# A change to a kernel

A Trainium2 kernel in raw Bass. Each change is traced through the code before it is run; then its result is given, and at the end why.

## The inputs

From the reference program:

~~~python
kernel_name = 'mk_xattn_ffn_d1_seqx_r8_21a750'
~~~

The reference program's inputs, by name, type and shape:

~~~text
x: float32 [16, 128, 256]
ctx_2048: float32 [16, 128, 256]
L0_xattn_Wq: float32 [256, 256]
L0_xattn_Wk: float32 [64, 256]
L0_xattn_Wv: float32 [64, 256]
L0_xattn_Wfc: float32 [256, 256]
L0_xattn_bfc: float32 [256]
L0_ffn_w_router: float32 [256, 16]
L0_ffn_we1: float32 [16, 256, 128]
L0_ffn_we3: float32 [16, 256, 128]
L0_ffn_we2: float32 [16, 128, 256]
L0_ffn_ws1: float32 [256, 512]
L0_ffn_ws3: float32 [256, 512]
L0_ffn_ws2: float32 [512, 256]
~~~

## The kernel

This version passes the check below. Parts that the changes do not touch are left out, as marked.

~~~python
import concourse.bass as bass
from concourse import mybir
from contextlib import ExitStack
P = 128
D = 256
KC = D // P
NB = 16
S = 128
T = NB * S
HD = 8
GROUPS, GH = 8, 4
HEADS = GROUPS * GH
# ... lines 13 to 19 stand in the diff
NC = T // CH
CT = CH // P
E = 16
TOP = 4
SHARED = 4
UNITS = SHARED + E
# ... lines 26 to 43 stand in the diff
    def weight_view(w):
        return w.rearrange("(k p) n -> p k n", p=P)
    with ExitStack() as ctx:
        def sb(name, shape, dt, where=ctx):
            return where.enter_context(nc.sbuf_tensor(name, shape, dt))
        def sem(name):
            return ctx.enter_context(nc.semaphore(name))
        ident = sb("ident", [P, P], f32)
        xres = sb("xres", [P, NB, D], f32)
        stats = sb("stats", [P, NB, 6], f32)
        mv = sb("mv", [P, NB, 2], f32)
        rstd = sb("rstd", [P, NB], f32)
        var = sb("var", [P, NB], f32)
        root = sb("root", [P, NB], f32)
        newton = sb("newton", [P, NB], f32)
        wr_raw = sb("wr_raw", [P, KC, E], f32)
        wr_hi = sb("wr_hi", [P, KC, E], f32r)
        wr_lo = sb("wr_lo", [P, KC, E], f32r)
        raw = [sb(f"raw{i}", [P, WU], f32) for i in range(2)]
        Wu = [sb(f"W{u}", [P, 2, WU], f32r) for u in range(EARLY)]
# ... lines 64 to 83 stand in the diff
            mx = [sb(f"mx{i}", [P, QUADS, HALVES, GH], f32, att) for i in range(STACKS)]
            mrow = [sb(f"mrow{i}", [HEADS, P], f32r, att) for i in range(STACKS)]
            rden = sb("rden", [P, HEADS // 2], f32, att)
            osum = sb("osum", [P, HEADS // 2, HD], f32, att)
            O = sb("O", [P, D], f32, att)
            OT = sb("OT", [P, KC, P], f32, att)
        ex = ExitStack()
        with ex:
# ... lines 92 to 100 left out
            with router:
# ... lines 102 to 105 left out
                tie = sb("tie", [P, NB, E], f32, router)
                rank = [sb("rank", [P, NB, E], f32, router), lg]
                top8 = sb("top8", [P, NB, 8], f32, router)
                cw = sb("cw", [P, NB, 2, E], f32, router)
                one = sb("one", [P, NB, 1], f32, router)
            Wu += [sb(f"W{u}", [P, 2, WU], f32r, ex) for u in range(UNITS - LATE, UNITS)]
        ysb = [raw[m][:, 0:CH] for m in range(KC)]
# ... lines 113 to 123 stand in the diff
        psH, psG, psC, psY = [psH0, psH1], [psG0, psG1], [psC0, psC1], [psY0, psY1]
        cwT_banks = [psC1, psY0, psY1, psC0]
        x_in = [sem(f"x_in{c}") for c in range(NC)]
        ctx_in = [sem(f"ctx_in{c}") for c in range(NC)]
        wq_in, wk_in, wv_in, wfc_in, bias_in, wr_in = (sem(n) for n in (
# ... lines 129 to 140 stand in the diff
        s_psum, max_made, maxT_psum, row_made = sem("s_psum"), sem("max_made"), sem("maxT_psum"), sem("row_made")
        row_in = [sem(f"row_in{i}") for i in range(STACKS)]
        st_psum, phi_made, p32_made, plo_made = sem("st_psum"), sem("phi_made"), sem("p32_made"), sem("plo_made")
        pv_done, o_read, half_made = sem("pv_done"), sem("o_read"), sem("half_made")
        oT_psum, oT_made, fc_done, x1_made = sem("oT_psum"), sem("oT_made"), sem("fc_done"), sem("x1_made")
        w_hi, w_lo, wr_cut = sem("w_hi"), sem("w_lo"), sem("wr_cut")
        x2_psum, x2_hi_made, x2_lo_made = sem("x2_psum"), sem("x2_hi_made"), sem("x2_lo_made")
        logits, shifted, exps, cw_made = sem("logits"), sem("shifted"), sem("exps"), sem("cw_made")
        cwT_psum, cwT_made, sel_zero, sel_made = sem("cwT_psum"), sem("cwT_made"), sem("sel_zero"), sem("sel_made")
        up_done, gate_done, silu_done, prod_done = sem("up_done"), sem("gate_done"), sem("silu_done"), sem("prod_done")
        ghi_made, glo_made, down_done = sem("ghi_made"), sem("glo_made"), sem("down_done")
        y_made, yT_psum, final, stored = sem("y_made"), sem("yT_psum"), sem("final"), sem("stored")
        class Steps:
            def __init__(self, eng, s):
                self.eng, self.s, self.n = eng, s, 0
            def link(self, ins):
                ins.then_inc(self.s, 1)
                self.n = self.n + 1
                self.eng.wait_ge(self.s, self.n)
        def known(v):
            return isinstance(v, int)
        def wait(eng, s, v):
            if not known(v) or v > 0:
# ... lines 164 to 184 stand in the diff
        @block.sync
        def _(sp):
# ... lines 187 to 246 stand in the diff
            sp.wait_ge(stored, 16 * NC)
        @block.scalar
        def _(act):
            act.dma_start(wk[:], weight_view(WkT)).then_inc(wk_in, 16)
            act.dma_start(cT[:, :, 0:CH], ctx_t[:, :, 0:CH]).then_inc(ctx_in[0], 16)
            act.dma_start(wv[:], weight_view(WvT)).then_inc(wv_in, 16)
            act.dma_start(wq[:], weight_view(WqT)).then_inc(wq_in, 16)
            for c in range(1, NC):
                act.dma_start(cT[:, :, c * CH:(c + 1) * CH], ctx_t[:, :, c * CH:(c + 1) * CH]).then_inc(ctx_in[c], 16)
# ... lines 256 to 278 stand in the diff
                    wait(act, pv_done, n - PR + 1)
                    act.activation(phi[r][:], psST[p % 2][:], ACT.Exp, scale=SCALE).then_inc(phi_made, 1)
                    wait(act, plo_made, n - PR + 1)
# ... lines 282 to 288 stand in the diff
                for k in range(KC):
                    act.activation(x2hi[:, k, c * CH:(c + 1) * CH], (psH, psG)[c % 2][k][:], ACT.Copy)\
                       .then_inc(x2_hi_made, 1)
            act.wait_ge(shifted, 1)
            act.activation(pr[:], lg[:], ACT.Exp).then_inc(exps, 1)
            for c in range(NC):
                act.wait_ge(cwT_psum, c + 1)
                act.activation(cwT[:, c * CH:(c + 1) * CH], cwT_banks[c][0:2 * E, :], ACT.Copy).then_inc(cwT_made, 1)
            def act_y(c):
                act.wait_ge(down_done, UNITS * (c + 1))
                wait(act, yT_psum, c)
                for m in range(KC):
                    act.activation(ysb[m], psY[m][:], ACT.Copy).then_inc(y_made, 1)
            def act_chunk(c):
                for u in range(UNITS):
                    n = UNITS * c + u
                    act.wait_ge(up_done, n + 1)
                    wait(act, glo_made, n - 1)
                    act.activation(h[u % 2][:], psH[u % 2][:], ACT.Silu).then_inc(silu_done, 1)
                    act.wait_ge(prod_done, n + 1)
                    wait(act, down_done, g_slot_used(n, u))
                    act.activation(ghi[u % GR][:], h[u % 2][:], ACT.Copy).then_inc(ghi_made, 1)
# ... lines 311 to 317 left out
        def _(pool):
            pool.memset(ident[:], 0.0).then_inc(ident_zero, 1)
            pool.wait_ge(ident_zero, 1)
            pool.affine_select(out=ident[:], in_=ident[:], compare_op=ALU.not_equal, fill=1.0, base=0,
                               pattern=[[-1, P]], channel_multiplier=1).then_inc(ident_made, 1)
            def load_raw(u):
                wait(pool, w_lo, u - 1)
                pool.dma_start(raw[u % 2][:], W[u]).then_inc(raw_in[u % 2], 16)
            def cut_lo(u):
                pool.wait_ge(w_hi, u + 1)
                pool.tensor_tensor(Wu[u][:, 1, :], raw[u % 2][:], Wu[u][:, 0, :].bitcast(f32), ALU.subtract)\
                    .then_inc(w_lo, 1)
                if u + 2 < UNITS:
# ... lines 331 to 342 stand in the diff
            for c in range(NC):
                pool.wait_ge(xn_made, CT * (c + 1))
                here = xres[:, c * CT:(c + 1) * CT, :]
                pool.tensor_tensor(here, here, bias[:].unsqueeze(1).broadcast_to([P, CT, D]), ALU.add)\
# ... lines 347 to 353 stand in the diff
            batches(pool, pool_batch)
            pool.wait_ge(x1_made, NB)
            pool.memset(sel[:].bitcast(f32), 0.0).then_inc(sel_zero, 1)
            for part in range(2):
                pool.wait_ge(sel_zero, part + 1)
                pool.affine_select(out=sel[:], in_=sel[:].bitcast(f32), compare_op=ALU.not_equal, fill=1.0,
                                   base=-E * part, pattern=[[-1, E], [0, P]], channel_multiplier=1)\
                    .then_inc(sel_zero if part == 0 else sel_made, 1)
            for u in range(EARLY, UNITS):
                cut_lo(u)
# ... lines 364 to 425 stand in the diff
                    wait(dve, maxT_psum, b - STACKS + 1)
                dve.tensor_reduce(mx[slot][:, :, g // GH, g % GH], psS[g % 2][:].rearrange("p (q t) -> p q t", q=QUADS),
                                  AX, ALU.max).then_inc(max_made, 1)
# ... lines 429 to 434 stand in the diff
                dve.reciprocal(rden[:], psO[:, :, 3 * HD])
                dve.tensor_reduce(osum[:], psO[:, :, 0:3 * HD].rearrange("p h (s d) -> p h d s", s=3), AX, ALU.add)\
                   .then_inc(o_read, 1)
                dve.wait_ge(o_read, 2 * b + half + 1)
                if half == 0:
                    wait(dve, oT_psum, b)
                dve.tensor_tensor(O[:, half * P:(half + 1) * P].rearrange("p (h d) -> p h d", d=HD), osum[:],
                                  rden[:].unsqueeze(2).broadcast_to([P, HEADS // 2, HD]), ALU.mult)\
                   .then_inc(half_made, 1)
            def residual(b):
                dve.wait_ge(fc_done, b + 1)
                here = xres[:, bass.ds(b, 1), :].rearrange("p b d -> p (b d)")
                dve.tensor_tensor(here, psM[:, D:2 * D], here, ALU.add).then_inc(x1_made, 1)
# ... lines 448 to 466 stand in the diff
            residual(NB - 1)
            steps.link(dve.tensor_copy(newton[:], rstd[:]))
# ... lines 469 to 475 stand in the diff
                        wait(dve, x2_psum, c)
                    normed(xn2[:, t, :], c * CT + t).then_inc(xn_made, 1)
                if c == 0:
                    dve.wait_ge(wr_in, 16)
                    steps.link(dve.tensor_copy(wr_hi[:], wr_raw[:]))
                    dve.tensor_tensor(wr_lo[:], wr_raw[:], wr_hi[:].bitcast(f32), ALU.subtract).then_inc(wr_cut, 1)
                for k in range(KC):
                    dve.wait_ge(x2_hi_made, KC * c + k + 1)
                    here = slice(c * CH, (c + 1) * CH)
                    dve.tensor_tensor(x2lo[:, k, here], (psH, psG)[c % 2][k][:], x2hi[:, k, here].bitcast(f32),
                                      ALU.subtract).then_inc(x2_lo_made, 1)
# ... lines 487 to 490 left out
            dve.tensor_tensor(lg[:], lps, one[:].broadcast_to(per_expert), ALU.subtract).then_inc(shifted, 1)
# ... lines 492 to 502 left out
            src = tie
            for i in range(4):
# ... lines 505 to 507 left out
                src = dst
# ... lines 509 to 517 left out
            dve.tensor_tensor(cw[:, :, 1, :].bitcast(f32r), lg[:], cw[:, :, 0, :], ALU.subtract).then_inc(cw_made, 1)
            def add_y(c):
                dve.wait_ge(yT_psum, c + 1)
                for i in range(2):
                    here = xres[:, bass.ds(c * CT + 2 * i, 2), :].rearrange("p b d -> p (b d)")
                    dve.tensor_tensor(here, psC[i][:], here, ALU.add).then_inc(final, 1)
            def dve_unit(n, u):
# ... lines 525 to 530 left out
                else:
                    steps.link(dve.tensor_tensor(hu, hu, psG[u % 2][:], ALU.mult))
                    dve.tensor_tensor(hu, hu, weights, ALU.mult).then_inc(prod_done, 1)
                dve.wait_ge(ghi_made, n + 1)
                wait(dve, down_done, g_slot_used(n, u))
                dve.tensor_tensor(glo[u % GR][:], hu, ghi[u % GR][:].bitcast(f32), ALU.subtract).then_inc(glo_made, 1)
            for u in range(UNITS):
                dve_unit(u, u)
                if EARLY + u < UNITS:
                    if EARLY + u >= UNITS - LATE:
                        dve.wait_ge(cwT_psum, NC)
                    cut_hi(EARLY + u)
            base = steps.n
            with dve.Fori(1, NC) as c:
                steps.n = base + E * (c - 1)
                for u in range(UNITS):
                    dve_unit(UNITS * c + u, u)
                    if u == 3:
                        add_y(c - 1)
            add_y(NC - 1)
# ... lines 551 to 566 stand in the diff
                for t in range(CT):
                    for k in range(KC):
# ... lines 569 to 595 stand in the diff
                pe.transpose(psM[0:HEADS, 0:P], mx[slot][:].rearrange("p q h j -> p (q h j)"), ident[:]).then_inc(maxT_psum, 1)
            def scores_T(b, p, slot, turn):
                wait(pe, p32_made, PAIRS * b + p - 1)
                if p == 0:
                    pe.wait_ge(row_in[slot], 16 * (turn + 1))
                for i in range(2):
                    g = 2 * p + i
                    half = g // QUADS
# ... lines 604 to 611 stand in the diff
                pe.wait_ge(plo_made, PAIRS * b + p + 1)
                for i in range(2 * GH):
                    g = 2 * p + i // GH
                    v = V3[:, bass.ds(b, 1), g, 0:3 * HD + 1].rearrange("p b d -> p (b d)")
                    to = psO[:, (p % 2) * 2 * GH + i, 0:3 * HD + 1]
                    mm(to, phi[r][:, i * S:(i + 1) * S], v, start=True, stop=False)
                    ins = mm(to, plo[r][:, i * S:(i + 1) * S], v, start=False, stop=True)
                ins.then_inc(pv_done, 1)
            def transpose_O(b):
                pe.wait_ge(half_made, 2 * (b + 1))
                pe.wait_ge(row_made, min(b + 3, NB) if known(b) else b + 3)
                wait(pe, x1_made, b)
                for k in range(KC):
                    ins = pe.transpose(psM[:, k * P:(k + 1) * P], O[:, k * P:(k + 1) * P], ident[:])
                ins.then_inc(oT_psum, 1)
            def project(b):
                pe.wait_ge(oT_made, b + 1)
                for k in range(KC):
# ... lines 630 to 662 stand in the diff
                wait(pe, x2_lo_made, KC * (c - 1))
                for t in range(CT):
                    pe.wait_ge(xn_made, NB + c * CT + t + 1)
# ... lines 666 to 670 left out
            for c in range(NC):
                pe.wait_ge(x2_lo_made, KC * (c + 1))
                for b in range(c * CT, (c + 1) * CT):
                    to = psC[0][:, b * E:(b + 1) * E]
# ... lines 675 to 680 left out
            def cut_products(to, w, col, c):
                i = 0
                for k in range(KC):
                    at = w[:, 0, col + k * P:col + (k + 1) * P], w[:, 1, col + k * P:col + (k + 1) * P]
# ... lines 685 to 688 left out
            def up(c, u):
                n = UNITS * c + u
                pe.wait_ge(w_lo, u + 1)
                wait(pe, silu_done, n - 1)
                cut_products(psH[u % 2][:], Wu[u], 0, c).then_inc(up_done, 1)
                wait(pe, prod_done, n - 1)
# ... lines 695 to 700 left out
            def down(c, u):
                if u == 0:
                    wait(pe, y_made, KC * c)
                pe.wait_ge(glo_made, UNITS * c + u + 1)
                for m in range(KC):
                    at = 2 * D + m * P
# ... lines 707 to 734 left out
            def weights_T():
# ... lines 736 to 741 left out
                pe.wait_ge(cwT_made, NC)
# ... lines 743 to 748 left out
def kernel(x, ctx_2048, L0_xattn_Wq, L0_xattn_Wk, L0_xattn_Wv, L0_xattn_Wfc, L0_xattn_bfc, L0_ffn_w_router,
# ... lines 750 to 755 left out
    def columns(w):
        return np.stack([w[:, u * P:(u + 1) * P] for u in range(SHARED)])
    a = {k: np.asarray(v) for k, v in dict(
        x=x, ctx=ctx_2048, Wq=L0_xattn_Wq, Wk=L0_xattn_Wk, Wv=L0_xattn_Wv, Wfc=L0_xattn_Wfc, bfc=L0_xattn_bfc,
        wr=L0_ffn_w_router, we1=L0_ffn_we1, we3=L0_ffn_we3, we2=L0_ffn_we2, ws1=L0_ffn_ws1, ws3=L0_ffn_ws3,
        ws2=L0_ffn_ws2).items()}
    wq = a["Wq"].reshape(HALVES, QUADS, GH, HD, D).transpose(0, 2, 1, 3, 4).reshape(D, D)
# ... lines 763 to 769 stand in the diff
    }
    nc = bacc.Bacc("TRN2", target_bir_lowering=False, num_devices=1)
    args, given = {}, {}
    for name, v in arrays.items():
        v = np.ascontiguousarray(v)
# ... lines 775 to 780 left out
~~~

## The check

Each version is built for the chip and then run in the instruction-level simulator with its race detector on. The run must end, and the outputs must be finite and agree with the reference within bounds. A version can fail by a data race, a semaphore race, a deadlock, NaN or inf, wrong values, a read of memory that it has not written, or a refusal by the build. The simulator fills memory that was never written with NaN and refuses most reads of bytes that still belong to an earlier tile. The race detector takes semaphore waits and drains, with what follows from them, as order. Queue order serves between TensorE's matmuls and transposes, except in the row-tile case below; on another engine it does not order a compute instruction's write after an earlier compute instruction's read, whatever the distance. It also counts as data races, when nothing orders them, two engines on one PSUM bank and 32-partition quadrant, reads included; two matmuls from different row tiles of one tiling mode into one bank and quadrant; and two Pool instructions in which different Q7 cores both read or both write the same 16 partitions, the cores being counted from each operand's start partition. A wait on an engine's compute instruction covers its earlier compute instructions. Most reads of SBUF or PSUM bytes last written under another tensor's name are refused, padding included.

## Change 1, to the kernel above

~~~diff
--- before.py
+++ after.py
@@ -13,7 +13,8 @@
 QUADS = 4
 HALVES = GROUPS // QUADS
 PARTS = 3
-ROWS = PARTS * HD
+GROUP_ROWS = QUADS * HD
+ROWS = PARTS * GROUP_ROWS
 SCALE = 1.0 / HD ** 0.5
 EPS = 1e-5
 CH = 512
@@ -26,18 +27,17 @@
 WU = 3 * D
 EARLY = 6
 QCOLS = HALVES * GH * S
-STACKS = 3
-PR = 3
+STACKS = 4
 PAIRS = GROUPS // 2
+PR = PAIRS
+QR = 2
 VW = 32
 GR = 3
 LATE = 2
-KROWS = HALVES * QUADS * HD
 def build(nc, x, ctxT, WqT, WkT, WvT, WfcT, bfc, wr, W, out):
     f32, f32r, f16, bf16 = mybir.dt.float32, mybir.dt.float32r, mybir.dt.float16, mybir.dt.bfloat16
     ALU, ACT, AX = mybir.AluOpType, mybir.ActivationFunctionType, mybir.AxisListType.X
-    q_dram = nc.dram_tensor("q_scratch", [PARTS, NB, QUADS * HD, QCOLS], f32, kind="Internal").ap()
-    k_dram = nc.dram_tensor("k_scratch", [PARTS, NB, QUADS * HD, HALVES * S], f32, kind="Internal").ap()
+    q_dram = nc.dram_tensor("q_scratch", [ROWS, HALVES * GH, T], f32, kind="Internal").ap()
     x_t = x.rearrange("(b p) d -> p b d", p=P)
     out_t = out.rearrange("(b p) d -> p b d", p=P)
     ctx_t = ctxT.rearrange("(k p) t -> p k t", p=P)
@@ -64,20 +64,22 @@
         att = ExitStack()
         with att:
             wq = sb("wq", [P, KC, D], f32, att)
-            wk = sb("wk", [P, KC, KROWS], f32, att)
+            wk = sb("wk", [P, KC, HALVES * ROWS], f32, att)
             wv = sb("wv", [P, KC, GROUPS * HD], f32, att)
             wfc = sb("wfc", [P, KC, D], f32, att)
             bias = sb("bias", [P, D], f32, att)
             cT = sb("cT", [P, KC, T], f32, att)
             xn = sb("xn", [P, CT, D], f32, att)
             xT = sb("xT", [P, KC, CH], f32, att)
-            qhl = [sb(f"qhl{c}", [P, HALVES, 2, CH], f32r, att) for c in range(NC)]
-            khl = [sb(f"khl{c}", [KROWS, 2, CH], f32r, att) for c in range(NC)]
+            qhl = [sb(f"qhl{c}", [P, HALVES, 2, CH], f32r, att) for c in range(QR)]
+            kst = sb("kst", [P, HALVES, T], f32r, att)
+            minus_hi = sb("minus_hi", [P, 1], f32, att)
+            in_part = sb("in_part", [P, PARTS, QUADS], f32, att)
+            own = sb("own", [P, QUADS], f32, att)
             vres = sb("vres", [P, CT, GROUPS, HD], f32, att)
             V3 = sb("V3", [P, NB, GROUPS, VW], bf16, att)
             qs = [sb(f"qs{i}", [P, QCOLS], f32r, att) for i in range(STACKS)]
             ks = [sb(f"ks{i}", [P, QUADS, HALVES, S], f32r, att) for i in range(STACKS)]
-            zeros = sb("zeros", [QUADS, QCOLS], f32, att)
             p32 = [sb(f"p32_{i}", [P, 2 * GH * S], f32, att) for i in range(PR)]
             phi = [sb(f"phi_{i}", [P, 2 * GH * S], f16, att) for i in range(PR)]
             plo = [sb(f"plo_{i}", [P, 2 * GH * S], f16, att) for i in range(PR)]
@@ -113,11 +115,11 @@
         def banks(shapes):
             with ExitStack() as here:
                 return [here.enter_context(nc.psum_tensor(name, shape, f32)) for name, shape in shapes]
-        psT, psK, psV, *psQ = banks([("psT", [P, KC, CH]), ("psK", [KROWS, CH]), ("psV", [P, 2 * CT, GROUPS * HD]),
+        psT, psK, psV, *psQ = banks([("psT", [P, KC, CH]), ("psK", [ROWS, CH]), ("psV", [P, 2 * CT, GROUPS * HD]),
                                      ("psQ0", [P, CH]), ("psQ1", [P, CH])])
-        psS0, psS1, psST0, psST1, psO, psM = banks([
-            ("psS0", [P, GH * S]), ("psS1", [P, GH * S]), ("psST0", [P, 2 * GH * S]), ("psST1", [P, 2 * GH * S]),
-            ("psO", [P, HEADS // 2, VW]), ("psM", [P, 2 * D])])
+        psST0, psST1, psO, psM, psS0, psS1 = banks([
+            ("psST0", [P, 2 * GH * S]), ("psST1", [P, 2 * GH * S]), ("psO", [P, HEADS // 2, VW]), ("psM", [P, 2 * D]),
+            ("psS0", [P, GH * S]), ("psS1", [P, GH * S])])
         psS, psST = [psS0, psS1], [psST0, psST1]
         psH0, psH1, psG0, psG1, psC0, psC1, psY0, psY1 = banks([
             (name, [P, CH]) for name in ("psH0", "psH1", "psG0", "psG1", "psC0", "psC1", "psY0", "psY1")])
@@ -129,12 +131,14 @@
             "wq_in", "wk_in", "wv_in", "wfc_in", "bias_in", "wr_in"))
         raw_in = [sem(f"raw_in{i}") for i in range(2)]
         ident_zero, ident_made, fill_made = sem("ident_zero"), sem("ident_made"), sem("fill_made")
-        ks_zero, ks_ready = sem("ks_zero"), sem("ks_ready")
+        ks_zero, ks_ready, ks_made = sem("ks_zero"), sem("ks_ready"), sem("ks_made")
+        part_ones, part_made = sem("part_ones"), sem("part_made")
         dve_steps = sem("dve_steps")
         var_made, root_made = sem("var_made"), sem("root_made")
         xn_made, xT_psum, xT_made = sem("xn_made"), sem("xT_psum"), sem("xT_made")
         k_psum, v_psum, q_psum = sem("k_psum"), sem("v_psum"), sem("q_psum")
-        hi_made, lo_made, v_made = sem("hi_made"), sem("lo_made"), sem("v_made")
+        k_hi_made, k_lo_made, v_made = sem("k_hi_made"), sem("k_lo_made"), sem("v_made")
+        q_hi_made, q_lo_made = sem("q_hi_made"), sem("q_lo_made")
         stacked = [sem(f"stacked{c}") for c in range(NC)]
         stack_in = [sem(f"stack_in{i}") for i in range(STACKS)]
         bias_added = sem("bias_added")
@@ -164,21 +168,23 @@
                 eng.wait_ge(s, v)
         def batches(eng, body):
             body(0, 0, 0)
-            with eng.Fori(0, 4) as i:
-                for u in range(1, 4):
-                    body(3 * i + u, u % 3, i + u // 3)
-            for b in range(13, NB):
-                body(b, b % 3, b // 3)
+            with eng.Fori(0, (NB - STACKS) // STACKS) as i:
+                for u in range(1, STACKS + 1):
+                    body(STACKS * i + u, u % STACKS, i + u // STACKS)
+            for b in range(NB - STACKS + 1, NB):
+                body(b, b % STACKS, b // STACKS)
+        CUTS = ((0,), (1, 2), (3, 4), (5,))
+        FIRST = (slice(0, CT), slice(CT, NB))
+        Q_PART, K_PART = (0, 1, 0), (0, 0, 1)
         def first(b):
             return known(b) and b == 0
         def last(b):
             return known(b) and b == NB - 1
-        def slot_after(slot, turn):
-            return (slot + 1) % STACKS, turn + (slot + 1) // STACKS
-        AHEAD = [(0, 1, 2), (3, 4, 5), (6, 7), ()]
-        STORES = PARTS * (HALVES * GH + 1)
-        STACKED = 16 * STORES
-        LOADS = 16 * (2 * QUADS + 1)
+        def slot_after(slot, turn, by):
+            return (slot + by) % STACKS, turn + (slot + by) // STACKS
+        def exists(b):
+            return not known(b) or 0 <= b < NB
+        STACKED = 16 * PARTS * HALVES
         def g_slot_used(n, u):
             return n - (GR - 1) if u >= GR else n - (UNITS % GR) + 1 if u < UNITS % GR else n - (UNITS % GR) - GR + 1
         block = ctx.enter_context(nc.Block())
@@ -187,60 +193,36 @@
             for c in range(NC):
                 sp.dma_start(xres[:, c * CT:(c + 1) * CT, :], x_t[:, c * CT:(c + 1) * CT, :]).then_inc(x_in[c], 16)
             def load_stack(b, slot):
-                for quad in range(QUADS):
-                    rows, here = slice(32 * quad, 32 * quad + ROWS), slice(HD * quad, HD * quad + HD)
-                    sp.dma_start(qs[slot][rows, :].bitcast(f32),
-                                 q_dram[:, bass.ds(b, 1), here, :].rearrange("s b p t -> s (b p) t"))\
-                      .then_inc(stack_in[slot], 16)
-                    sp.dma_start(ks[slot][rows, quad, :, :].rearrange("p h t -> p (h t)").bitcast(f32),
-                                 k_dram[:, bass.ds(b, 1), here, :].rearrange("s b p t -> s (b p) t"))\
-                      .then_inc(stack_in[slot], 16)
-                sp.dma_start(qs[slot][ROWS:P:32, :].bitcast(f32), zeros[:]).then_inc(stack_in[slot], 16)
-            def stores(c):
-                bs = slice(c * CT, (c + 1) * CT)
-                for part in range(PARTS):
-                    q_part, k_part = ((0, 0), (1, 0), (0, 1))[part]
-                    for half in range(HALVES):
-                        for j in range(GH):
-                            at = (half * GH + j) * S
-                            yield (q_dram[part, bs, :, at:at + S].rearrange("b p t -> p b t"),
-                                   qhl[c][32 * j:32 * j + 32, half, q_part, :])
-                    yield (k_dram[part, bs, :, :].rearrange("b p (h t) -> (p h) b t", h=HALVES), khl[c][:, k_part, :])
-            def store(c, which):
-                for to, src in list(stores(c))[which]:
-                    sp.dma_start(to, src.bitcast(f32).rearrange("p (b t) -> p b t", b=CT)).then_inc(stacked[c], 16)
-            for c in range(2):
-                sp.wait_ge(hi_made, 3 * (c + 1))
-                sp.wait_ge(lo_made, 3 * (c + 1))
-                store(c, slice(0, STORES))
+                sp.dma_start(qs[slot][0:ROWS, :].bitcast(f32).rearrange("p (g t) -> p g t", t=S),
+                             q_dram.rearrange("p g (b t) -> p g b t", t=S)[:, :, bass.ds(b, 1), :]
+                             .rearrange("p g b t -> p g (b t)")).then_inc(stack_in[slot], 16)
+            def store(c, part):
+                for half in range(HALVES):
+                    sp.dma_start(q_dram[part * GROUP_ROWS:(part + 1) * GROUP_ROWS, half * GH:(half + 1) * GH,
+                                        c * CH:(c + 1) * CH].rearrange("r j t -> j r t"),
+                                 qhl[c % QR][:, half, Q_PART[part], :].bitcast(f32)).then_inc(stacked[c], 16)
+            for c in range(NC):
+                sp.wait_ge(q_hi_made, HALVES * (c + 1))
+                for part in (0, 2):
+                    store(c, part)
+                sp.wait_ge(q_lo_made, HALVES * (c + 1))
+                store(c, 1)
                 if c == 0:
                     sp.wait_ge(stacked[0], STACKED)
-                    sp.wait_ge(fill_made, 2)
-                    sp.wait_ge(ks_ready, STACKS)
                     for b in range(STACKS):
                         load_stack(b, b)
+            sp.wait_ge(fill_made, 1)
             def sp_batch(b, slot, turn):
                 sp.wait_ge(row_made, b + 1)
-                sp.dma_start(qs[slot][ROWS:P:32, :].bitcast(f32), mrow[slot][:].bitcast(f32)).then_inc(row_in[slot], 16)
-                if known(b) and b < 2 * STACKS:
-                    c, third = 2 + b // 3, STORES // 3
-                    if b % 3 == 0:
-                        sp.wait_ge(hi_made, 3 * (c + 1))
-                        sp.wait_ge(lo_made, 3 * (c + 1))
-                    store(c, slice(b % 3 * third, (b % 3 + 1) * third))
-                if not first(b) and not (known(b) and b + 2 >= NB):
-                    if known(b) and b < 7 and (b + 2) % CT == 0:
-                        sp.wait_ge(stacked[(b + 2) // CT], STACKED)
+                sp.dma_start(qs[slot][ROWS:ROWS + QUADS, :].bitcast(f32), mrow[slot][:].bitcast(f32))\
+                  .then_inc(row_in[slot], 16)
+                if first(b):
+                    for c in range(1, NC):
+                        sp.wait_ge(stacked[c], STACKED)
+                elif exists(b + STACKS - 1):
                     sp.wait_ge(st_psum, PAIRS * b)
-                    load_stack(b + 2, (slot + 2) % STACKS)
-            for b in range(7):
-                sp_batch(b, b % 3, b // 3)
-            sp.wait_ge(stacked[3], STACKED)
-            with sp.Fori(2, 4) as i:
-                for u in range(1, 4):
-                    sp_batch(3 * i + u, u % 3, i + u // 3)
-            for b in range(13, NB):
-                sp_batch(b, b % 3, b // 3)
+                    load_stack(b + STACKS - 1, (slot + STACKS - 1) % STACKS)
+            batches(sp, sp_batch)
             for c in range(NC):
                 sp.wait_ge(final, 2 * (c + 1))
                 sp.dma_start(out_t[:, c * CT:(c + 1) * CT, :], xres[:, c * CT:(c + 1) * CT, :]).then_inc(stored, 16)
@@ -256,23 +238,27 @@
             act.dma_start(bias[:], bfc.partition_broadcast(P)).then_inc(bias_in, 16)
             act.dma_start(wfc[:], weight_view(WfcT)).then_inc(wfc_in, 16)
             act.dma_start(wr_raw[:], weight_view(wr)).then_inc(wr_in, 16)
-            act.wait_ge(var_made, 1)
-            act.activation(root[:], var[:], ACT.Sqrt).then_inc(root_made, 1)
-            for c in range(NC):
+            for n, bs in enumerate(FIRST):
+                act.wait_ge(var_made, n + 1)
+                act.activation(root[:, bs], var[:, bs], ACT.Sqrt).then_inc(root_made, 1)
+            for c in range(NC):
+                for half in range(HALVES):
+                    act.wait_ge(k_psum, HALVES * c + half + 1)
+                    act.activation(kst[0:ROWS, half, c * CH:(c + 1) * CH], psK[:], ACT.Copy).then_inc(k_hi_made, 1)
                 act.wait_ge(xT_psum, c + 1)
                 wait(act, q_psum, 2 * c)
                 act.activation(xT[:], psT[:], ACT.Copy).then_inc(xT_made, 1)
-                act.wait_ge(k_psum, c + 1)
-                act.activation(khl[c][:, 0, :], psK[:], ACT.Copy).then_inc(hi_made, 1)
                 for half in range(HALVES):
                     act.wait_ge(q_psum, 2 * c + half + 1)
-                    act.activation(qhl[c][:, half, 0, :], psQ[half][:], ACT.Copy).then_inc(hi_made, 1)
+                    if half == 0 and c >= QR:
+                        act.wait_ge(stacked[c - QR], STACKED)
+                    act.activation(qhl[c % QR][:, half, 0, :], psQ[half][:], ACT.Copy).then_inc(q_hi_made, 1)
             def act_oT(b):
                 act.wait_ge(oT_psum, b + 1)
                 act.activation(OT[:].rearrange("p k t -> p (k t)"), psM[:, 0:D], ACT.Copy).then_inc(oT_made, 1)
             def act_batch(b, slot, turn):
                 for p in range(PAIRS):
-                    n, r = PAIRS * b + p, (slot + p) % PR
+                    n, r = PAIRS * b + p, p
                     if p == 3 and not first(b):
                         act_oT(b - 1)
                     act.wait_ge(st_psum, n + 1)
@@ -282,7 +268,7 @@
                     act.activation(p32[r][:], psST[p % 2][:], ACT.Exp, scale=SCALE).then_inc(p32_made, 1)
             batches(act, act_batch)
             act_oT(NB - 1)
-            act.wait_ge(var_made, 2)
+            act.wait_ge(var_made, len(FIRST) + 1)
             act.activation(root[:], var[:], ACT.Sqrt).then_inc(root_made, 1)
             for c in range(NC):
                 act.wait_ge(x2_psum, c + 1)
@@ -331,12 +317,22 @@
                     load_raw(u + 2)
             load_raw(0)
             load_raw(1)
+            pool.memset(in_part[:], 1.0).then_inc(part_ones, 1)
+            pool.wait_ge(part_ones, 1)
+            pool.affine_select(out=in_part[:], in_=in_part[:], compare_op=ALU.is_ge, fill=0.0, base=0,
+                               pattern=[[-GROUP_ROWS, PARTS], [-HD, QUADS]], channel_multiplier=1).then_inc(part_ones, 1)
+            pool.wait_ge(part_ones, 2)
+            pool.affine_select(out=in_part[:], in_=in_part[:], compare_op=ALU.is_ge, fill=0.0, base=HD - 1,
+                               pattern=[[GROUP_ROWS, PARTS], [HD, QUADS]], channel_multiplier=-1).then_inc(part_made, 1)
+            pool.wait_ge(ks_zero, 1)
+            pool.wait_ge(part_made, 1)
             for slot in range(STACKS):
-                pool.wait_ge(ks_zero, 1)
-                pool.affine_select(out=ks[slot][:].rearrange("p q h t -> p q (h t)"),
-                                   in_=ks[slot][:].rearrange("p q h t -> p q (h t)").bitcast(f32),
-                                   compare_op=ALU.not_equal, fill=-1.0, base=-ROWS,
-                                   pattern=[[-32, QUADS], [0, HALVES * S]], channel_multiplier=1).then_inc(ks_ready, 1)
+                if slot > 0:
+                    pool.wait_ge(ks_ready, slot)
+                rows = ks[slot][ROWS:P, :, :, :].rearrange("p q h t -> p q (h t)")
+                pool.affine_select(out=rows, in_=rows.bitcast(f32), compare_op=ALU.not_equal, fill=-1.0, base=0,
+                                   pattern=[[-1, QUADS], [0, HALVES * S]], channel_multiplier=1).then_inc(ks_ready, 1)
+            pool.wait_ge(ks_ready, STACKS)
             for u in range(EARLY):
                 cut_lo(u)
             pool.wait_ge(bias_in, 16)
@@ -347,7 +343,7 @@
                     .then_inc(bias_added, 1)
             def pool_batch(b, slot, turn):
                 for p in range(PAIRS):
-                    n, r = PAIRS * b + p, (slot + p) % PR
+                    n, r = PAIRS * b + p, p
                     pool.wait_ge(p32_made, n + 1)
                     wait(pool, pv_done, n - PR + 1)
                     pool.tensor_tensor(plo[r][:], p32[r][:], phi[r][:], ALU.subtract).then_inc(plo_made, 1)
@@ -364,62 +360,20 @@
         @block.vector
         def _(dve):
             steps = Steps(dve, dve_steps)
-            def make_rstd(times):
-                steps.link(dve.tensor_scalar(var[:], mv[:, :, 1], EPS, None, ALU.add))
-                dve.tensor_copy(newton[:], var[:]).then_inc(var_made, 1)
+            def make_rstd(times, bs):
+                steps.link(dve.tensor_scalar(var[:, bs], mv[:, bs, 1], EPS, None, ALU.add))
+                dve.tensor_copy(newton[:, bs], var[:, bs]).then_inc(var_made, 1)
                 dve.wait_ge(root_made, times)
-                steps.link(dve.reciprocal(rstd[:], root[:]))
-                steps.link(dve.tensor_tensor(newton[:], rstd[:], rstd[:], ALU.mult))
-                steps.link(dve.tensor_tensor(newton[:], newton[:], var[:], ALU.mult))
-                steps.link(dve.tensor_scalar(newton[:], newton[:], -0.5, 1.5, ALU.mult, ALU.add))
-                steps.link(dve.tensor_tensor(rstd[:], rstd[:], newton[:], ALU.mult))
+                steps.link(dve.reciprocal(rstd[:, bs], root[:, bs]))
+                steps.link(dve.tensor_tensor(newton[:, bs], rstd[:, bs], rstd[:, bs], ALU.mult))
+                steps.link(dve.tensor_tensor(newton[:, bs], newton[:, bs], var[:, bs], ALU.mult))
+                steps.link(dve.tensor_scalar(newton[:, bs], newton[:, bs], -0.5, 1.5, ALU.mult, ALU.add))
+                steps.link(dve.tensor_tensor(rstd[:, bs], rstd[:, bs], newton[:, bs], ALU.mult))
             def cut_hi(u):
                 dve.wait_ge(raw_in[u % 2], 16 * (u // 2 + 1))
                 dve.tensor_copy(Wu[u][:, 0, :], raw[u % 2][:]).then_inc(w_hi, 1)
             def normed(to, b):
                 return dve.tensor_scalar(to, xres[:, b, :], mv[:, b, 0:1], rstd[:, b:b + 1], ALU.subtract, ALU.mult)
-            for slot in range(STACKS):
-                ins = dve.memset(ks[slot][:].bitcast(f32), 0.0)
-            ins.then_inc(ks_zero, 1)
-            for b in range(NB):
-                if b % CT == 0:
-                    dve.wait_ge(x_in[b // CT], 16)
-                ins = dve.bn_stats(stats[:, b, :], xres[:, b, :])
-            steps.link(ins)
-            for b in range(NB):
-                ins = dve.bn_aggr(mv[:, b, :], stats[:, b, :])
-            steps.link(ins)
-            make_rstd(1)
-            for slot in range(STACKS):
-                dve.memset(qs[slot][:].bitcast(f32), 0.0)
-            dve.memset(zeros[:], 0.0).then_inc(fill_made, 1)
-            dve.memset(V3[:], 1.0).then_inc(fill_made, 1)
-            dve.wait_ge(fill_made, 2)
-            cut_hi(0)
-            cut_hi(1)
-            for c in range(NC):
-                for t in range(CT):
-                    if t == 0:
-                        wait(dve, xT_psum, c)
-                    normed(xn[:, t, :], c * CT + t).then_inc(xn_made, 1)
-                dve.wait_ge(v_psum, c + 1)
-                vps = psV[:, 0:CT, :].rearrange("p t (g d) -> p t g d", g=GROUPS)
-                part = [V3[:, c * CT:(c + 1) * CT, :, HD * i:HD * (i + 1)] for i in range(3)]
-                steps.link(dve.tensor_copy(part[0], vps))
-                steps.link(dve.tensor_tensor(vres[:], vps, part[0], ALU.subtract))
-                steps.link(dve.tensor_copy(part[1], vres[:]))
-                steps.link(dve.tensor_tensor(vres[:], vres[:], part[1], ALU.subtract))
-                dve.tensor_copy(part[2], vres[:]).then_inc(v_made, 1)
-                dve.wait_ge(hi_made, 3 * c + 1)
-                dve.tensor_tensor(khl[c][:, 1, :], psK[:], khl[c][:, 0, :].bitcast(f32), ALU.subtract)\
-                   .then_inc(lo_made, 1)
-                for half in range(HALVES):
-                    dve.wait_ge(hi_made, 3 * c + half + 2)
-                    dve.tensor_tensor(qhl[c][:, half, 1, :], psQ[half][:], qhl[c][:, half, 0, :].bitcast(f32),
-                                      ALU.subtract).then_inc(lo_made, 1)
-                cut_hi(2 + c)
-            for u in range(2 + NC, EARLY):
-                cut_hi(u)
             def maximum(b, g, slot):
                 dve.wait_ge(s_psum, GROUPS * b + g + 1)
                 if g == 0:
@@ -429,6 +383,78 @@
             def max_row(b, slot):
                 dve.wait_ge(maxT_psum, b + 1)
                 dve.tensor_copy(mrow[slot][:], psM[0:HEADS, 0:P]).then_inc(row_made, 1)
+            def first_maxima(i):
+                for g in (2 * i, 2 * i + 1):
+                    maximum(0, g, 0)
+            for slot in range(STACKS):
+                ins = dve.memset(ks[slot][ROWS:P, :, :, :].bitcast(f32), 0.0)
+            ins.then_inc(ks_zero, 1)
+            steps.link(dve.memset(minus_hi[:], 0.0))
+            dve.memset(minus_hi[2 * GROUP_ROWS:ROWS, :], -1.0)
+            for n, bs in enumerate(FIRST):
+                for b in range(bs.start, bs.stop):
+                    if b % CT == 0:
+                        dve.wait_ge(x_in[b // CT], 16)
+                    ins = dve.bn_stats(stats[:, b, :], xres[:, b, :])
+                steps.link(ins)
+                for b in range(bs.start, bs.stop):
+                    ins = dve.bn_aggr(mv[:, b, :], stats[:, b, :])
+                steps.link(ins)
+                make_rstd(n + 1, bs)
+                if n == 0:
+                    for t in range(CT):
+                        normed(xn[:, t, :], t).then_inc(xn_made, 1)
+            dve.wait_ge(part_made, 1)
+            dve.tensor_reduce(own[:], in_part[:].rearrange("p s q -> p q s"), AX, ALU.add)
+            for slot in range(STACKS):
+                dve.memset(qs[slot][ROWS:P, :].bitcast(f32), 0.0)
+            steps.link(dve.memset(V3[:], 1.0))
+            dve.memset(newton[:], 0.0).then_inc(fill_made, 1)
+            def keys_lo(c, half):
+                here = kst[0:ROWS, half, c * CH:(c + 1) * CH]
+                dve.wait_ge(k_hi_made, HALVES * c + half + 1)
+                dve.scalar_tensor_tensor(here, here.bitcast(f32), minus_hi[0:ROWS, :], psK[:], ALU.mult, ALU.add)\
+                   .then_inc(k_lo_made, 1)
+            def block_keys(b, slot):
+                for quad in range(QUADS):
+                    ins = dve.tensor_scalar(ks[slot][0:ROWS, quad, :, :],
+                                            kst[0:ROWS, :, bass.ds(b * S, S)].bitcast(f32),
+                                            own[0:ROWS, quad:quad + 1], None, ALU.mult)
+                ins.then_inc(ks_made, 1)
+            for c in range(NC):
+                if c > 0:
+                    dve.wait_ge(xT_psum, c)
+                    for t in range(CT):
+                        normed(xn[:, t, :], c * CT + t).then_inc(xn_made, 1)
+                if c == NC - 1:
+                    first_maxima(0)
+                keys_lo(c, 0)
+                dve.wait_ge(v_psum, c + 1)
+                vps = psV[:, 0:CT, :].rearrange("p t (g d) -> p t g d", g=GROUPS)
+                part = [V3[:, c * CT:(c + 1) * CT, :, HD * i:HD * (i + 1)] for i in range(3)]
+                steps.link(dve.tensor_copy(part[0], vps))
+                steps.link(dve.tensor_tensor(vres[:], vps, part[0], ALU.subtract))
+                steps.link(dve.tensor_copy(part[1], vres[:]))
+                steps.link(dve.tensor_tensor(vres[:], vres[:], part[1], ALU.subtract))
+                dve.tensor_copy(part[2], vres[:]).then_inc(v_made, 1)
+                if c == NC - 1:
+                    first_maxima(1)
+                keys_lo(c, 1)
+                if c == NC - 1:
+                    first_maxima(2)
+                for half in range(HALVES):
+                    dve.wait_ge(q_hi_made, HALVES * c + half + 1)
+                    if half == 0 and c >= QR:
+                        dve.wait_ge(stacked[c - QR], STACKED)
+                    dve.tensor_tensor(qhl[c % QR][:, half, 1, :], psQ[half][:], qhl[c % QR][:, half, 0, :].bitcast(f32),
+                                      ALU.subtract).then_inc(q_lo_made, 1)
+                if c == 0:
+                    dve.wait_ge(k_lo_made, HALVES)
+                    dve.wait_ge(ks_ready, STACKS)
+                    for b in range(STACKS):
+                        block_keys(b, b)
+                for u in CUTS[c]:
+                    cut_hi(u)
             def combine(b, half):
                 dve.wait_ge(pv_done, PAIRS * b + 2 * half + 2)
                 wait(dve, half_made, 2 * b + half)
@@ -448,19 +474,30 @@
                 dve.wait_ge(x1_made, b + 1)
                 dve.bn_stats(stats[:, bass.ds(b, 1), :].rearrange("p b s -> p (b s)"), here)
             def dve_batch(b, slot, turn):
-                nslot, _ = slot_after(slot, turn)
-                if not last(b):
-                    for p in range(PAIRS):
-                        for g in AHEAD[p]:
-                            maximum(b + 1, g, nslot)
-                    max_row(b + 1, nslot)
+                one_on, two_on, three_on = ((slot + i) % STACKS for i in (1, 2, 3))
+                if exists(b + 1):
+                    for g in (4, 5):
+                        maximum(b + 1, g, one_on)
+                if not first(b) and exists(b + 3):
+                    dve.wait_ge(st_psum, PAIRS * b)
+                    block_keys(b + 3, three_on)
+                if exists(b + 1):
+                    for g in (6, 7):
+                        maximum(b + 1, g, one_on)
                 if not first(b):
                     combine(b - 1, 1)
+                if exists(b + 1):
+                    max_row(b + 1, one_on)
+                if exists(b + 2):
+                    for g in range(4):
+                        maximum(b + 2, g, two_on)
+                if not first(b):
                     residual(b - 1)
                 combine(b, 0)
-            for g in range(GROUPS):
-                maximum(0, g, 0)
+            first_maxima(3)
             max_row(0, 0)
+            for g in range(4):
+                maximum(1, g, 1)
             dve.wait_ge(bias_added, NC)
             batches(dve, dve_batch)
             combine(NB - 1, 1)
@@ -469,7 +506,7 @@
             for b in range(NB):
                 ins = dve.bn_aggr(mv[:, b, :], stats[:, b, :])
             steps.link(ins)
-            make_rstd(2)
+            make_rstd(len(FIRST) + 1, slice(0, NB))
             for c in range(NC):
                 for t in range(CT):
                     if t == 0:
@@ -551,16 +588,30 @@
         @block.tensor
         def _(pe):
             mm = pe.matmul
-            pe.wait_ge(ident_made, 1)
+            def scores(b, g, slot, turn):
+                if g == 0:
+                    pe.wait_ge(stack_in[slot], 16 * (turn + 1))
+                    pe.wait_ge(ks_made, b + 1)
+                wait(pe, max_made, GROUPS * b + g - 1)
+                mm(psS[g % 2][:], qs[slot][0:ROWS, g * S:(g + 1) * S], ks[slot][0:ROWS, :, g // GH, :],
+                   start=True, stop=True).then_inc(s_psum, 1)
+            def keys(c, half):
+                wait(pe, k_lo_made, HALVES * c + half)
+                for k in range(KC):
+                    ins = mm(psK[:], wk[:, k, half * ROWS:(half + 1) * ROWS], cT[:, k, c * CH:(c + 1) * CH],
+                             start=k == 0, stop=k == KC - 1)
+                ins.then_inc(k_psum, 1)
+            def first_scores(c, i):
+                if c == NC - 1:
+                    for g in (2 * i, 2 * i + 1):
+                        scores(0, g, 0, 0)
             for c in range(NC):
                 cs = c * CH
                 if c == 0:
                     pe.wait_ge(wk_in, 16)
                 pe.wait_ge(ctx_in[c], 16)
-                wait(pe, lo_made, 3 * c - 2)
-                for k in range(KC):
-                    ins = mm(psK[:], wk[:, k, :], cT[:, k, cs:cs + CH], start=k == 0, stop=k == KC - 1)
-                ins.then_inc(k_psum, 1)
+                keys(c, 0)
+                first_scores(c, 0)
                 if c == 0:
                     pe.wait_ge(wv_in, 16)
                 wait(pe, v_made, c)
@@ -569,27 +620,26 @@
                         ins = mm(psV[:, t, :], cT[:, k, cs + t * P:cs + (t + 1) * P], wv[:, k, :],
                                  start=k == 0, stop=k == KC - 1)
                 ins.then_inc(v_psum, 1)
+                keys(c, 1)
+                first_scores(c, 1)
+                if c == 0:
+                    pe.wait_ge(ident_made, 1)
                 wait(pe, xT_made, c)
                 for t in range(CT):
                     pe.wait_ge(xn_made, c * CT + t + 1)
                     for k in range(KC):
                         ins = pe.transpose(psT[:, k, t * P:(t + 1) * P], xn[:, t, k * P:(k + 1) * P], ident[:])
                 ins.then_inc(xT_psum, 1)
+                first_scores(c, 2)
                 if c == 0:
                     pe.wait_ge(wq_in, 16)
                 pe.wait_ge(xT_made, c + 1)
                 for half in range(HALVES):
-                    wait(pe, lo_made, 3 * (c - 1) + half + 2)
+                    wait(pe, q_lo_made, HALVES * (c - 1) + half + 1)
                     for k in range(KC):
                         ins = mm(psQ[half][:], wq[:, k, half * P:(half + 1) * P], xT[:, k, :],
                                  start=k == 0, stop=k == KC - 1)
                     ins.then_inc(q_psum, 1)
-            def scores(b, g, slot, turn):
-                if g == 0:
-                    pe.wait_ge(stack_in[slot], LOADS * (turn + 1))
-                wait(pe, max_made, GROUPS * b + g - 1)
-                ins = mm(psS[g % 2][:], qs[slot][:, g * S:(g + 1) * S], ks[slot][:, :, g // GH, :], start=True, stop=True)
-                ins.then_inc(s_psum, 1)
             def maxima_T(b, slot):
                 pe.wait_ge(max_made, GROUPS * (b + 1))
                 wait(pe, x1_made, b - 2)
@@ -604,8 +654,8 @@
                     ins = mm(psST[p % 2][:, i * GH * S:(i + 1) * GH * S], ks[slot][:, g % QUADS, half, :],
                              qs[slot][:, half * GH * S:(half + 1) * GH * S], start=True, stop=True)
                 ins.then_inc(st_psum, 1)
-            def values(b, p, slot):
-                r = (slot + p) % PR
+            def values(b, p):
+                r = p
                 if p % 2 == 0:
                     wait(pe, o_read, 2 * b + p // 2)
                 pe.wait_ge(phi_made, PAIRS * b + p + 1)
@@ -630,33 +680,39 @@
                     ins = mm(psM[:, D:2 * D], OT[:, k, :], wfc[:, k, :], start=k == 0, stop=k == KC - 1)
                 ins.then_inc(fc_done, 1)
             def pe_batch(b, slot, turn):
-                nslot, nturn = slot_after(slot, turn)
-                before = (slot + STACKS - 1) % STACKS
+                one_on, two_on = slot_after(slot, turn, 1), slot_after(slot, turn, 2)
                 for p in range(PAIRS):
                     if p == 3 and not first(b):
                         transpose_O(b - 1)
                     scores_T(b, p, slot, turn)
-                    if not last(b):
-                        for g in AHEAD[p]:
-                            scores(b + 1, g, nslot, nturn)
-                    if p == 2 and not last(b):
-                        maxima_T(b + 1, nslot)
-                    if p >= 2:
-                        values(b, p - 2, slot)
-                    elif not first(b):
-                        values(b - 1, p + 2, before)
-                if not first(b):
-                    project(b - 1)
+                    if p < 2:
+                        if exists(b + 1):
+                            scores(b + 1, 2 * p + 4, *one_on)
+                            scores(b + 1, 2 * p + 5, *one_on)
+                        if not first(b):
+                            values(b - 1, p + 2)
+                    else:
+                        if exists(b + 2):
+                            scores(b + 2, 2 * p - 4, *two_on)
+                        if p == 2 and exists(b + 1):
+                            maxima_T(b + 1, one_on[0])
+                        if exists(b + 2):
+                            scores(b + 2, 2 * p - 3, *two_on)
+                        if p == 3 and not first(b):
+                            project(b - 1)
+                        values(b, p - 2)
+            first_scores(NC - 1, 3)
             pe.wait_ge(xT_made, NC)
             pe.wait_ge(v_made, NC)
-            pe.wait_ge(lo_made, 3 * NC)
-            for g in range(GROUPS):
-                scores(0, g, 0, 0)
+            pe.wait_ge(k_lo_made, HALVES * NC)
+            pe.wait_ge(q_lo_made, HALVES * NC)
             maxima_T(0, 0)
+            for g in range(4):
+                scores(1, g, 1, 0)
             pe.wait_ge(wfc_in, 16)
             batches(pe, pe_batch)
             for p in (2, 3):
-                values(NB - 1, p, (NB - 1) % STACKS)
+                values(NB - 1, p)
             transpose_O(NB - 1)
             project(NB - 1)
             for c in range(NC):
@@ -763,7 +819,7 @@
     shared = np.concatenate([halves_of(columns(a["ws1"])), halves_of(columns(a["ws3"])),
                              a["ws2"].reshape(SHARED, P, D)], axis=-1)
     experts = np.concatenate([halves_of(a["we1"]), halves_of(a["we3"]), a["we2"]], axis=-1)
-    wk = a["Wk"].reshape(HALVES, QUADS, HD, D).transpose(1, 2, 0, 3).reshape(KROWS, D)
+    wk = np.repeat(a["Wk"].reshape(HALVES, 1, GROUP_ROWS, D), PARTS, axis=1).reshape(HALVES * ROWS, D)
     arrays = {
         "x": a["x"].reshape(T, D), "ctxT": a["ctx"].reshape(T, D).T, "WqT": wq.T, "WkT": wk.T, "WvT": a["Wv"].T,
         "WfcT": a["Wfc"].T, "bfc": a["bfc"], "wr": a["wr"], "W": np.concatenate([shared, experts]),
~~~

### Trace

1. Hunks in order.
- Constants: `GROUP_ROWS`=32, `ROWS`=96, `STACKS`=4, `PR`=4, `QR`=2. `q_dram` becomes [96, 8, 2048] and `k_dram` goes.
- SBUF: `wk` grows, `qhl` has 2 slots, `kst`/`minus_hi`/`in_part`/`own` are new, `khl` and `zeros` go.
- PSUM: `psK` is [96,512]. Attention banks become psST0 0-1, psST1 2-3, psO 4, psM 5, psS0 6, psS1 7.
- Semaphores: `ks_made`, `part_*`, `k_hi/k_lo_made`, `q_hi/q_lo_made`.
- `batches` has period 4. Stores are 6 DMAs per chunk, the load is one DMA per block.
- ACT: root in pieces, two key halves. Pool: masks, and -1 rows at partition 96.
- DVE: split rstd, `keys_lo`, `block_keys`, new maxima order. PE: early scores, new batch order. Host: `wk` rows repeated.

2. Space. `qhl` loses 16384 bytes per partition, `khl` 16384, `zeros` 4096. Added are `kst` 16384, `qs` and `ks` 4096 each, `p32`/`phi`/`plo` 8192, `wk` 1024 and under 1 KiB of small ones. The sum is negative, so there is no overflow.

3. Do the key values keep their meaning? Host rows are (half, part, 32), so `wk[:, k, half * ROWS:(half + 1) * ROWS]` puts three copies of quad*8+d in psK rows 0-95. ACT writes the rounded copy to `kst`. `keys_lo` computes kst*minus_hi + psK, with `minus_hi` 0 on rows 0-63 and -1 on 64-95: high, high, low. Stored query parts are `Q_PART = (0, 1, 0)`: high, low, high. The products are hi·hi, lo·hi, hi·lo, the three wanted. `minus_hi`'s second memset has no increment, but the following `steps.link(ins)` waits on a later DVE instruction and covers it.

4. Mask. The selects keep p-32s-8q >= 0 and 7-p+32s+8q >= 0, so one is left exactly on the 8 rows of (s,q). `own[p,q]` sums over s. `block_keys` multiplies all 96 rows, giving each quad its own rows and zero elsewhere. DVE waits `part_made` before reading, and `steps.link(dve.memset(V3[:], 1.0))` covers `own`.

5. Pool at start partition 96: cores 0 and 1 work there instead of 6 and 7. Can that clash? Each select is waited: `pool.wait_ge(ks_ready, slot)`, then `pool.wait_ge(ks_ready, STACKS)` before `cut_lo`, and `part_made` before the first. The condition is row - quad with base 0, so relative rows 0-3 receive -1, physical rows 96-99. This takes the channel index as counted from the operand's start; the Trainium skill does not say.

6. Query store. Source partition j*32+r and destination `"r j t -> j r t"` walk the same flat order, and r = quad*8+d agrees with the host's `transpose(0, 2, 1, 3, 4)`. Six DMAs give 96 = `STACKED`. Slot reuse: for c=2, ACT and DVE both wait `stacked[0]` at 96. Blocks 0-3 are all chunk 0 and load after `stacked[0]`; batch 0 on SP waits chunks 1-3 before any load of block 4.

7. Uninitialised rows? `scores` reads rows 0-95 only, filled by DMA and `block_keys`. `scores_T` reads all 128. `qs` 96-127 is zeroed and linked, then `fill_made` gates the row DMA. `ks` 96-127 comes from the memset and select, and DVE's `dve.wait_ge(ks_ready, STACKS)` precedes every `ks_made`. The row DMA maps q*8+h*4+j of `mrow` onto row 96+q, columns (h*4+j)*128.

8. Prologue for deadlock, c=3. PE: keys half 0 (needs k_lo 6), scores 0-1, V, keys half 1 (k_lo 7), scores 2-3, transposes, scores 4-5, Q. DVE: xn, maxima 0-1, keys_lo 0, V cuts, maxima 2-3, keys_lo 1, maxima 4-5, q_lo, cut 5, maxima 6-7. Scores 2 needs max_made 1, scores 4 needs 3; both stand earlier. ACT takes both key halves before xT, and PE's second half does not need that xT. For c=0, xn is made before `keys_lo`. `cut_hi(5)` needs raw from Pool, whose `cut_lo(3)` needs only `w_hi` 4. No cycle.

9. Banks. Early scores use 6 and 7, outside psT 0-1, psK 2, psV 3, psQ 4-5. `maxima_T(0, 0)` writes bank 5 after `q_lo_made` 8; the waits on xT, v and k_lo clear 0-3. In the FFN, psH and psG take 0-3 after `xn_made` past NB, which follows the last residual, hence every attention read.

10. Batch b=5 on psM. `maxima_T(6)` waits x1_made 4, so residual(3) has read. `transpose_O(4)` waits row_made 7, so max_row(6) has read, and half_made 10. `project(4)` waits oT_made 5. Batch 6's `maxima_T(7)` waits x1_made 5, residual(4). Each user of bank 5 is separated.

11. Slots at b=5. `block_keys(8)` writes slot 0, last used by block 4; DVE waits st_psum 20, and matmuls complete in order. SP loads block 8 under the same wait. PE's scores(7) needs ks_made 8, reached in batch 4, and stack_in[3] at 32, loaded in SP batch 4. At the tail, b=13 makes no block 16, `exists(16)` being false; blocks 4-15 come from b=1..12. The loop covers 1-12, then 13-15.

12. Do maxima and values interlock? DVE in batch b: (b+1) 4-5, keys, 6-7, combine(b-1,1), row, (b+2) 0-3, residual, combine(b,0). PE issues values(b-1,3) before `maxima_T(b+1)`, so combine(b-1,1) can finish. values(b,0) waits o_read 2b, given by that combine. scores(b+2,2) needs the maximum of (b+2,0), after the row; `transpose_O` needs the same row. combine(b,0) needs pv_done 4b+2, from the last values of p=3, and values(b,2) comes only in the next batch. ACT's phi reuse waits pv_done n-3 with four slots: scores_T(b,3) needs p32 of 4b+1, hence pv_done 4b-2, already 4b. No cycle.

13. `mrow` reuse: max_row(b) follows maxima_T(b), which PE issues after scores_T(b-4) waited on its row DMA. `kst` chunk 3 is read long after PE's `k_lo_made` 8 wait, which reaches DVE through `maxT_psum`. `newton`'s memset follows linked reads.

14. Weighing. No fault was found. The riskiest new access is the in-loop `block_keys` overwrite of `ks`, closed by `dve.wait_ge(st_psum, PAIRS * b)`. Residual doubt lies in the offset-96 select and the [4,32,512] to [128,512] DMA shapes. The version is expected to pass.

Verdict before the run: it passes the check (chance of passing: 82 in 100).

### Result

The version passed the check.

## Why change 1 passed

A near version failed with a data race:

~~~text
RaceCondition: Serialization hazard (Pool instruction with Q7 core 6 reading SBUF partitions 96-111 then Pool instruction with Q7 core 0 reading SBUF partitions 96-111): the earlier instruction is Pool instruction #12 and engine Pool is only synchronized with Pool instructions through #11 when the current instruction issues; two Q7 cores both reading, or both writing, the same 16 SBUF partitions at the same time can corrupt data and hang the Pool engine (seen on trn2 hardware). Make the Pool engine wait for the earlier instruction's completion before it issues the current one.
Earlier instruction:
[cut]
~~~

From that version to this one:

~~~diff
--- before.py
+++ after.py
@@ -325,9 +325,13 @@
             pool.affine_select(out=in_part[:], in_=in_part[:], compare_op=ALU.is_ge, fill=0.0, base=HD - 1,
                                pattern=[[GROUP_ROWS, PARTS], [HD, QUADS]], channel_multiplier=-1).then_inc(part_made, 1)
+            pool.wait_ge(ks_zero, 1)
+            pool.wait_ge(part_made, 1)
             for slot in range(STACKS):
-                pool.wait_ge(ks_zero, 1)
+                if slot > 0:
+                    pool.wait_ge(ks_ready, slot)
                 rows = ks[slot][ROWS:P, :, :, :].rearrange("p q h t -> p q (h t)")
                 pool.affine_select(out=rows, in_=rows.bitcast(f32), compare_op=ALU.not_equal, fill=-1.0, base=0,
                                    pattern=[[-1, QUADS], [0, HALVES * S]], channel_multiplier=1).then_inc(ks_ready, 1)
+            pool.wait_ge(ks_ready, STACKS)
             for u in range(EARLY):
                 cut_lo(u)
~~~

The easiest place to break is Pool. With `ROWS` at 96, `ks[slot][ROWS:P, :, :, :]` starts at partition 96, so cores are counted from there: core 0 takes partitions 96-111. The `in_part` selects and `cut_lo` start at 0, so core 6 takes those same partitions. The message states the deciding rule: two Q7 cores may not both read, or both write, the same 16 partitions unless Pool waits for the earlier instruction. The Trainium skill's GPSIMD engine page adds that consecutive Pool instructions are no barrier between cores.

The near version had `ks_zero` waits but none on `part_made`. Its message, core 6 then core 0 on 96-111, likely names the last `in_part` select and the first `ks` select (the instructions are cut). `pool.wait_ge(part_made, 1)` orders that pair. `pool.wait_ge(ks_ready, STACKS)` orders the opposite change, core 0 back to core 6, before `cut_lo`. Removing that one alone was not run. Between two `ks` selects the cores are the same, so the message's rule does not ask for the `ks_ready, slot` waits.

Before the change, the select took all of `ks[slot][:]` from partition 0, so core 6 kept 96-111 throughout.

The trace in hindsight. The forecast was right. Step 5 decided it: it named cores 0 and 1 in place of 6 and 7 and closed both changes with `part_made` and `ks_ready`. 

Step 14 ranked `block_keys` as riskiest; its `st_psum` wait does hold (20 at b=5), but the near version broke at the spot of step 5. Step 5 also rested on a guess, that the select's channel index counts from the operand's start. The pass settles that for the simulator, along with step 14's doubt about the DMA shapes. On a chip both are not run.

To carry over. When a change moves a Pool compute operand to another start partition, recount which Q7 core serves each 16 partitions, and look for a Pool wait on completion both before it and before the next Pool instruction with a different start.
